# Cross-engine ordering in a hand-synchronised, software-pipelined attention and FP4 feed-forward kernel: sharing of the projection PSUM bank

A Trainium2 kernel in raw Bass, reviewed for correctness before it was run.

## The reference

~~~python
import numpy as np
import jax
import jax.numpy as jnp
def _softmax(x, axis=-1):
    return jax.nn.softmax(x, axis=axis)
def _gelu(x):
    return jax.nn.gelu(x, approximate=True)
def _silu(x):
    return jax.nn.silu(x)
def _sigmoid(x):
    return jax.nn.sigmoid(x)
def _layernorm(x, axis=-1, eps=1e-05):
    m = jnp.mean(x, axis=axis, keepdims=True)
    v = jnp.var(x, axis=axis, keepdims=True)
    return (x - m) / jnp.sqrt(v + eps)
def _scatter_add(tgt, idx, src, axis=0):
    return tgt.at[idx].add(src)
def _segment_sum(src, seg, n):
    return jax.ops.segment_sum(src, seg, n)
kernel_name = 'mk_seq_postln_d1_jaxref_r4_0025b4'
def setup_inputs(seed: int=0):
    np.random.seed(seed)
    _w = jnp.asarray
    def _L0_attn_setup():
        import jax, jax.numpy as jnp
        import numpy as np
        B, S, D = (2, 512, 256)
        H = 16
        HD = D // H
        SCALE = HD ** (-0.5)
        EPS = 1e-12
        def _rope_sin_cos(length, half, dtype):
            positions = jnp.arange(length, dtype=dtype)
            freqs = jnp.arange(half, dtype=dtype)
            inv_freq = 1.0 / 2500 ** (freqs / max(1, half))
            theta = jnp.einsum('s,f->sf', positions, inv_freq)
            return (jnp.sin(theta)[None, None], jnp.cos(theta)[None, None])
        def _rotate(x, sin, cos):
            x_even = x[..., 0::2]
            x_odd = x[..., 1::2]
            r_even = x_even * cos - x_odd * sin
            r_odd = x_even * sin + x_odd * cos
            return jnp.stack([r_even, r_odd], axis=-1).reshape(x.shape)
        key = jax.random.key(seed)
        k1, k2, k3 = jax.random.split(key, 3)
        tokens = jax.random.normal(k1, (B, S, D), dtype=jnp.float32)
        qkv_w = jax.random.normal(k2, (3 * D, D), dtype=jnp.float32) * D ** (-0.5)
        qkv_b = jnp.zeros((3 * D,), dtype=jnp.float32)
        out_w = jax.random.normal(k3, (D, D), dtype=jnp.float32) * D ** (-0.5)
        out_b = jnp.zeros((D,), dtype=jnp.float32)
        return {'tokens': tokens, 'qkv_w': qkv_w, 'qkv_b': qkv_b, 'out_w': out_w, 'out_b': out_b}
    _L0_attn_in = _L0_attn_setup()
    def _L0_ffn_setup():
        import jax, jax.numpy as jnp
        import numpy as np
        BLOCK = 16
        _GRID = jnp.array([0.0, 0.5, 1.0, 1.5, 2.0, 3.0, 4.0, 6.0], dtype=jnp.float32)
        _MID = jnp.array([0.25, 0.75, 1.25, 1.75, 2.5, 3.5, 5.0], dtype=jnp.float32)
        def fp4_quant_dequant(x):
            shape = x.shape
            xb = x.reshape(shape[:-1] + (shape[-1] // BLOCK, BLOCK))
            scale = jnp.max(jnp.abs(xb), axis=-1, keepdims=True) / 6.0
            scale = jnp.maximum(scale, jnp.float32(1e-12))
            xn = xb / scale
            idx = jnp.searchsorted(_MID, jnp.abs(xn))
            q = _GRID[idx] * jnp.sign(xn) * scale
            return q.reshape(shape)
        def fp4_linear(x, w):
            xq = fp4_quant_dequant(x)
            wq = fp4_quant_dequant(w)
            return jnp.einsum('bsk,nk->bsn', xq, wq)
        key = jax.random.key(seed)
        k1, k2, k3, k4 = jax.random.split(key, 4)
        H, I = (256, 704)
        x = jax.random.normal(k1, (4, 1024, H), dtype=jnp.float32)
        w_gate = jax.random.normal(k2, (I, H), dtype=jnp.float32) * 0.02
        w_up = jax.random.normal(k3, (I, H), dtype=jnp.float32) * 0.02
        w_down = jax.random.normal(k4, (H, I), dtype=jnp.float32) * 0.02
        return {'x': x, 'w_gate': w_gate, 'w_up': w_up, 'w_down': w_down}
    _L0_ffn_in = _L0_ffn_setup()
    _d = {'L0_attn_tokens': _L0_attn_in['tokens'], 'L0_attn_qkv_w': _L0_attn_in['qkv_w'], 'L0_attn_qkv_b': _L0_attn_in['qkv_b'], 'L0_attn_out_w': _L0_attn_in['out_w'], 'L0_attn_out_b': _L0_attn_in['out_b'], 'L0_ffn_w_gate': _L0_ffn_in['w_gate'], 'L0_ffn_w_up': _L0_ffn_in['w_up'], 'L0_ffn_w_down': _L0_ffn_in['w_down']}
    _x0 = _d['L0_attn_tokens']
    _d['L0_attn_tokens'] = jax.random.normal(jax.random.fold_in(jax.random.key(seed), 1), (8, 1024, 256), dtype=_x0.dtype)
    del _x0
    return _d
def reference(L0_attn_tokens, L0_attn_qkv_w, L0_attn_qkv_b, L0_attn_out_w, L0_attn_out_b, L0_ffn_w_gate, L0_ffn_w_up, L0_ffn_w_down):
    def _L0_attn_ref(tokens, qkv_w, qkv_b, out_w, out_b):
        import jax, jax.numpy as jnp
        import numpy as np
        B, S, D = (2, 512, 256)
        H = 16
        HD = D // H
        SCALE = HD ** (-0.5)
        EPS = 1e-12
        def _rope_sin_cos(length, half, dtype):
            positions = jnp.arange(length, dtype=dtype)
            freqs = jnp.arange(half, dtype=dtype)
            inv_freq = 1.0 / 2500 ** (freqs / max(1, half))
            theta = jnp.einsum('s,f->sf', positions, inv_freq)
            return (jnp.sin(theta)[None, None], jnp.cos(theta)[None, None])
        def _rotate(x, sin, cos):
            x_even = x[..., 0::2]
            x_odd = x[..., 1::2]
            r_even = x_even * cos - x_odd * sin
            r_odd = x_even * sin + x_odd * cos
            return jnp.stack([r_even, r_odd], axis=-1).reshape(x.shape)
        batch, length, _ = tokens.shape
        qkv = tokens @ qkv_w.T + qkv_b
        qkv = qkv.reshape(batch, length, 3, H, HD)
        qkv = jnp.transpose(qkv, (0, 3, 1, 2, 4))
        q, k, v = (qkv[..., 0, :], qkv[..., 1, :], qkv[..., 2, :])
        sin, cos = _rope_sin_cos(length, HD // 2, q.dtype)
        q = _rotate(q, sin, cos)
        k = _rotate(k, sin, cos)
        q = q / jnp.maximum(jnp.linalg.norm(q, axis=-1, keepdims=True), EPS)
        k = k / jnp.maximum(jnp.linalg.norm(k, axis=-1, keepdims=True), EPS)
        scores = jnp.einsum('bhqd,bhkd->bhqk', q, k) * SCALE
        attn = jax.nn.softmax(scores, axis=-1)
        out = jnp.einsum('bhqk,bhkd->bhqd', attn, v)
        out = jnp.transpose(out, (0, 2, 1, 3)).reshape(batch, length, D)
        return out @ out_w.T + out_b
    def _L0_ffn_ref(x, w_gate, w_up, w_down):
        import jax, jax.numpy as jnp
        import numpy as np
        BLOCK = 16
        _GRID = jnp.array([0.0, 0.5, 1.0, 1.5, 2.0, 3.0, 4.0, 6.0], dtype=jnp.float32)
        _MID = jnp.array([0.25, 0.75, 1.25, 1.75, 2.5, 3.5, 5.0], dtype=jnp.float32)
        def fp4_quant_dequant(x):
            shape = x.shape
            xb = x.reshape(shape[:-1] + (shape[-1] // BLOCK, BLOCK))
            scale = jnp.max(jnp.abs(xb), axis=-1, keepdims=True) / 6.0
            scale = jnp.maximum(scale, jnp.float32(1e-12))
            xn = xb / scale
            idx = jnp.searchsorted(_MID, jnp.abs(xn))
            q = _GRID[idx] * jnp.sign(xn) * scale
            return q.reshape(shape)
        def fp4_linear(x, w):
            xq = fp4_quant_dequant(x)
            wq = fp4_quant_dequant(w)
            return jnp.einsum('bsk,nk->bsn', xq, wq)
        gate = fp4_linear(x, w_gate)
        y = fp4_linear(x, w_up)
        h = jax.nn.silu(gate) * y
        return fp4_linear(h, w_down)
    x = L0_attn_tokens
    x = _layernorm(x + _L0_attn_ref(x, L0_attn_qkv_w, L0_attn_qkv_b, L0_attn_out_w, L0_attn_out_b), axis=-1)
    x = _layernorm(x + _L0_ffn_ref(x, L0_ffn_w_gate, L0_ffn_w_up, L0_ffn_w_down), axis=-1)
    return x
_drawn_inputs = setup_inputs
def setup_inputs(seed=0):
    import zlib
    import numpy as np
    out = dict(_drawn_inputs(seed))
    spreads = {'L0_attn_qkv_b': (0.0, 0.1), 'L0_attn_out_b': (0.0, 0.1)}
    factors = {}
    for name, (base, spread) in spreads.items():
        noise = np.random.default_rng([zlib.crc32(name.encode()), seed]).standard_normal(out[name].shape)
        drawn = base * np.exp(spread * noise) if base else spread * noise
        out[name] = jnp.asarray(drawn.astype(out[name].dtype))
    for name, factor in factors.items():
        out[name] = (out[name] * factor).astype(out[name].dtype)
    return out
~~~

## The kernel before

This version failed with a data race:

~~~text
PsumBankConflict: PSUM bank conflict (core 0): PE WRITE(bank0) and the earlier DVE READ(bank0) both use PSUM bank 5, partitions 0-31, and nothing orders them: the earlier instruction is DVE instruction #121 and engine PE is only synchronized with DVE instructions through #120. Two engines may not access one 2048-byte PSUM bank within the same 32-partition quadrant at the same time, reads included and whether or not their bytes overlap (here partitions 0-127 on DVE and 0-127 on PE): the bank is one single-ported RAM per partition and the hardware does not arbitrate. On trn2 the NEFF runs to completion and NRT reports TRAINIUM_NC_ERROR_TYPE_PSUM_COLLISION (NRT_EXEC_COMPLETED_WITH_ERR, code 1004), a colliding read can return corrupted data and a colliding Activation or DVE write is mostly dropped; measured for every pairing of a PE write, an Activation read or write and a DVE read or write in one block, clean across quadrants and across banks. Order the two with a semaphore wait, or put them on different banks. (neuron-cc's scheduler fences such pairs, in a pass concourse does not run; Tile serializes the accesses to each PSUM bank.)
Prior Instruction I-4385 : DVE TensorTensor wait:S[pe_a1]>=2 out=[dt.float32@vbuf_set:[[4096, 128], [1, 256]]] in=[dt.float32@bank0_set:[[512, 128], [1, 256]], dt.float32@qkvb_set+512:[[768, 128], [1, 256]]] op=AluOpType.add  update:S[vec_a1]++1
[cut]
~~~

~~~python
from contextlib import ExitStack
import concourse.bass as bass
from concourse import mybir
ALU = mybir.AluOpType
ACT = mybir.ActivationFunctionType
AX_X = mybir.AxisListType.X
F32 = mybir.dt.float32
F16 = mybir.dt.float16
I32 = mybir.dt.int32
P = 128
FP4_BLOCK = 16
EXPONENT = 0x7F800000
SNAP = 1.5 * 2.0 ** 22
BELOW = 1.0 - 2.0 ** -24
QK_SCALE = 1024.0
LN_EPS = 1e-5
def attention_and_fp4_ffn(nc, x, xT, qkv_wT, qkv_b, out_wT, out_b, gate_up_w, down_w,
                          rope_cos, rope_sin, identity, out):
    D, TOKENS = xT.shape
    SEQ = rope_cos.shape[0]
    HD = rope_cos.shape[1]
    H = D // HD
    I = down_w.shape[1]
    DC = D // P
    IC = -(-I // P)
    HALF = I // 2
    KB = SEQ // P
    TILES = TOKENS // P
    PAIRS = H // 2
    GH = 4
    NQ = 512
    QH = SEQ // NQ
    UNITS = TILES
    assert (H // GH) * QH == KB and TOKENS // SEQ * KB == UNITS
    QN = 4 * HD
    NB_I, NB_D = I // FP4_BLOCK, D // FP4_BLOCK
    GU_TILES = 2 * I // P
    SM_SCALE = float(HD) ** -0.5 / QK_SCALE ** 2
    LAG = dict(a1=0, a2=1, prep=KB, attn=KB + 1, post=KB + 2, c1=2 * KB + 2, c2=2 * KB + 3)
    STEPS = UNITS + LAG["c2"]
    def active(u):
        return frozenset(s for s, lag in LAG.items() if 0 <= u - lag < UNITS)
    runs, u = [], 0
    while u < STEPS:
        v = u + 1
        begins = u == 0 or not active(u) <= active(u - 1) or (u > 1 and not active(u - 1) <= active(u - 2))
        if not begins:
            while v < STEPS and active(v) == active(u):
                v += 1
        runs.append((u, v))
        u = v
    with ExitStack() as ctx:
        def sb(name, shape, dt=F32):
            return ctx.enter_context(nc.sbuf_tensor(name, shape, dt))
        def sem(name):
            return ctx.enter_context(nc.semaphore(name))
        ident = sb("ident", [P, P])
        ident16 = sb("ident16", [P, P], F16)
        wqkv = sb("wqkv", [P, DC, 3 * D])
        wout = sb("wout", [P, DC, D])
        wgu = sb("wgu", [P, DC, 2 * I])
        wdn = sb("wdn", [P, IC, D])
        qkvb = sb("qkvb", [P, 3 * D])
        outb = sb("outb", [P, D])
        cosb = sb("cosb", [P, KB, HD])
        sinb = sb("sinb", [P, KB, HD])
        mhalf = sb("mhalf", [P, 2 * H])
        ones = sb("ones", [P, D])
        epsb = sb("epsb", [P, 1])
        xT_s = sb("xT_s", [P, DC, P])
        qk = sb("qk", [P, 2 * D])
        sq = sb("sq", [P, 2 * D])
        rot_c = sb("rot_c", [P, 2 * D])
        rot_s = sb("rot_s", [P, 2 * D])
        ssq = sb("ssq", [P, 2 * H])
        rnorm = sb("rnorm", [P, 2 * H])
        qkn = sb("qkn", [P, 2 * H, HD])
        qk16 = sb("qk16", [P, 2 * H, 4, HD], F16)
        kT = sb("kT", [P, 2 * PAIRS, SEQ], F16)
        qT = sb("qT", [P, 2 * PAIRS, SEQ], F16)
        vbuf = sb("vbuf", [P, 2 * KB, D])
        qpad = sb("qpad", [P, 2 * GH * NQ], F16)
        vst = sb("vst", [P, KB, GH, 2 * HD])
        prob = sb("prob", [P, 2, GH, NQ])
        osb = sb("osb", [P, NQ])
        x_s = sb("x_s", [P, D])
        xb = sb("xb", [P, D])
        oraw = sb("oraw", [P, DC, P])
        osum = sb("osum", [P, DC, P])
        onT = sb("onT", [P, DC, P])
        y1 = sb("y1", [P, D])
        x1 = sb("x1", [P, D])
        x1res = sb("x1res", [P, D])
        xq = sb("xq", [P, D])
        xqT = sb("xqT", [P, DC, P])
        th = sb("th", [P, I])
        h = sb("h", [P, I])
        hq = sb("hq", [P, IC * P])
        hqT = sb("hqT", [P, IC, P])
        y2 = sb("y2", [P, D])
        o_s = sb("o_s", [P, D])
        am = sb("am", [P, NB_I])
        sc = sb("sc", [P, NB_I])
        ri = sb("ri", [P, NB_I])
        xn = sb("xn", [P, I])
        ex = sb("ex", [P, I])
        carrier = sb("carrier", [P, 1])
        st1 = sb("st1", [P, 6])
        mv1 = sb("mv1", [P, 2])
        ve1 = sb("ve1", [P, 1])
        rs1 = sb("rs1", [P, 1])
        st2 = sb("st2", [P, 6])
        mv2 = sb("mv2", [P, 2])
        ve2 = sb("ve2", [P, 1])
        rs2 = sb("rs2", [P, 1])
        scores = ctx.enter_context(nc.psum_tensor("scores", [P, 2, 2, NQ], F32))
        pv = ctx.enter_context(nc.psum_tensor("pv", [P, NQ], F32))
        bank = [ctx.enter_context(nc.psum_tensor(f"bank{i}", [P, 512], F32)) for i in range(3)]
        BA, BC0, BC1 = bank
        oS = nc.dram_tensor("attn_outT", [TOKENS // SEQ * H * 2 * HD, SEQ], F32).ap()
        ORDER = {
            "pe_a1": ["qk", "v"],
            "pe_a2": ["qT", "kT"],
            "pe_sc": [f"s{j}{p}" for j in range(KB) for p in range(2)],
            "pe_pv": [f"o{j}" for j in range(KB)],
            "pe_c1": ["attn_out", "xT"],
            "pe_c2": ["g0", "u0", "g1", "u1", "hTa", "hTb", "down"],
            "act_a1": ["square"],
            "act_a2": ["hi_q", "hi_k", "qT"],
            "act_exp": [f"e{j}{p}" for j in range(KB) for p in range(2)],
            "act_post": ["osb"],
            "act_c1": ["xqT"],
            "act_c2": ["th0", "th1", "hTa", "hTb"],
            "vec_a1": ["qk", "v", "rot_s", "ssq", "clamp"],
            "vec_a2": ["norm", "kT"],
            "vec_prep": ["qpad0", "qpad1"],
                        "vec_c1": ["recip", "onT", "y", "stats", "aggr", "x1"] + [f"quant{i}" for i in range(9)],
            "vec_c2": ["s0", "h0", "s1", "h1"] + [f"quant{i}" for i in range(9)] + ["y", "stats", "aggr", "out"],
            "pool_a1": ["rot_c", "rot", "rnorm"],
            "pool_a2": ["lo_q", "lo_k"],
            "pool_attn": ["v_head", "v_tail"],
            "pool_c1": ["xb", "veps", "rstd"],
            "pool_c2": ["x1res", "veps", "rstd"],
        }
        S = {name: sem(name) for name in ORDER}
        def at(name, step, i):
            return len(ORDER[name]) * i + ORDER[name].index(step) + 1
        def wait(eng, name, step, i):
            if not isinstance(i, int) or i >= 0:
                eng.wait_ge(S[name], at(name, step, i))
        d_const = sem("d_const")
        d_setup = sem("d_setup")
        d_down = sem("d_down")
        d_xT = sem("d_xT")
        d_x = sem("d_x")
        d_oraw = sem("d_oraw")
        d_osb = sem("d_osb")
        d_out = sem("d_out")
        su_vec, su_pe, su_act, su_pool = sem("su_vec"), sem("su_pe"), sem("su_act"), sem("su_pool")
        N_CONST = 7
        N_ORAW = 2 * DC
        def tile_columns(buf, t):
            return buf[:, bass.ds(((t // KB) % 2) * PAIRS, PAIRS), bass.ds((t % KB) * P, P)]
        block = ctx.enter_context(nc.Block())
        def steps(eng, unit):
            for first, end in runs:
                if end - first == 1:
                    unit(first, active(first))
                else:
                    with eng.Fori(first, end) as u:
                        unit(u, active(first))
        @block.sync
        def _(sp):
            for dst, src in ((ident[:], identity), (wqkv[:], qkv_wT.rearrange("(c p) n -> p c n", p=P)),
                             (wout[:], out_wT.rearrange("(c p) n -> p c n", p=P)),
                             (qkvb[:], qkv_b.partition_broadcast(P)), (outb[:], out_b.partition_broadcast(P)),
                             (cosb[:], rope_cos.rearrange("(t p) d -> p t d", p=P)),
                             (sinb[:], rope_sin.rearrange("(t p) d -> p t d", p=P))):
                sp.dma_start(dst, src).then_inc(d_const, 16)
            for i in range(GU_TILES):
                if i:
                    sp.wait_ge(su_vec, 1 + 9 * i)
                sp.dma_start(x1[:], gate_up_w[i * P:(i + 1) * P, :]).then_inc(d_setup, 16)
            for i in range(DC):
                if i:
                    sp.wait_ge(su_vec, 1 + 9 * (GU_TILES + i))
                sp.dma_start(h[:], down_w[i * P:(i + 1) * P, :]).then_inc(d_down, 16)
            def unit(u, on_):
                if "a1" in on_:
                    t = u - LAG["a1"]
                    wait(sp, "pe_a1", "v", t - 1)
                    sp.dma_start(xT_s[:], xT[:, bass.ds(t * P, P)].rearrange("(c p) n -> p c n", p=P))\
                      .then_inc(d_xT, 16)
                if "c1" in on_:
                    t = u - LAG["c1"]
                    wait(sp, "pool_c1", "xb", t - 1)
                    sp.dma_start(x_s[:], x[bass.ds(t * P, P), :]).then_inc(d_x, 16)
                    wait(sp, "vec_c1", "onT", t - 1)
                    sp.wait_ge(d_osb, 16 * (t + KB))
                    head = oS[:, bass.ds((t % KB) * P, P)].rearrange("(c h r) n -> c h r n", h=PAIRS, r=2 * HD)
                    for c in range(DC):
                        group = bass.ds((t // KB) * DC + c, 1)
                        sp.dma_start(oraw[:, c, :], head[group, :, 0:HD, :]).then_inc(d_oraw, 16)
                        sp.dma_start(osum[:, c, :], head[group, :, HD:2 * HD, :]).then_inc(d_oraw, 16)
                if "post" in on_:
                    a = u - LAG["post"]
                    wait(sp, "act_post", "osb", a)
                    row = (a // QH) * (GH * 2 * HD)
                    sp.dma_start(oS[bass.ds(row, P), bass.ds((a % QH) * NQ, NQ)], osb[:]).then_inc(d_osb, 16)
                if "c2" in on_:
                    t = u - LAG["c2"]
                    wait(sp, "vec_c2", "out", t)
                    sp.dma_start(out[bass.ds(t * P, P), :], o_s[:]).then_inc(d_out, 16)
            steps(sp, unit)
            sp.wait_ge(d_out, 16 * TILES)
            sp.wait_ge(d_osb, 16 * UNITS)
        @block.tensor
        def _(pe):
            pe.wait_ge(d_const, 16 * N_CONST)
            for i in range(GU_TILES):
                pe.wait_ge(su_vec, 1 + 9 * (i + 1))
                if i:
                    pe.wait_ge(su_act, i)
                for c in range(DC):
                    last = pe.transpose(BC0[:, c * P:(c + 1) * P], xq[:, c * P:(c + 1) * P], ident[:])
                last.then_inc(su_pe, 1)
            for i in range(DC):
                pe.wait_ge(su_vec, 1 + 9 * (GU_TILES + i + 1))
                pe.wait_ge(su_act, GU_TILES + 2 * i)
                for c in range(4):
                    last = pe.transpose(BC0[:, c * P:(c + 1) * P], hq[:, c * P:(c + 1) * P], ident[:])
                last.then_inc(su_pe, 1)
                for c in range(4, IC):
                    last = pe.transpose(BC1[:, (c - 4) * P:(c - 3) * P], hq[:, c * P:(c + 1) * P], ident[:])
                last.then_inc(su_pe, 1)
            pe.wait_ge(su_act, GU_TILES + 2 * DC)
            pe.wait_ge(su_vec, 1 + 9 * (GU_TILES + DC) + 1)
            pe.wait_ge(su_pool, 2)
            def unit(u, on_):
                ta1, ta2 = u - LAG["a1"], u - LAG["a2"]
                a = u - LAG["attn"]
                tc1, tc2 = u - LAG["c1"], u - LAG["c2"]
                if "attn" in on_:
                    k_base = ((a // QH) % KB) * (2 * SEQ)
                    q_base = (a % 2) * (GH * NQ)
                    if not isinstance(a, int):
                        k_base, q_base = pe.snap(k_base), pe.snap(q_base)
                k_flat = kT[:].rearrange("p h n -> p (h n)")
                def score(j):
                    if j == 0:
                        wait(pe, "vec_prep", "qpad1", a)
                    for p in range(2):
                        wait(pe, "act_exp", f"e{(j - 1) % KB}{p}", a if j else a - 1)
                        for ab in range(2):
                            last = pe.matmul(scores[:, p, ab, :],
                                             k_flat[:, bass.ds(k_base + (p * SEQ + j * P), P)],
                                             qpad[:, bass.ds(q_base + (2 * p + ab) * NQ, NQ)],
                                             start=True, stop=True)
                        last.then_inc(S["pe_sc"], 1)
                def output(j, a):
                    if j == 0:
                        wait(pe, "pool_attn", "v_head", a)
                        wait(pe, "act_post", "osb", a - 1)
                    if j == KB - 1:
                        wait(pe, "pool_attn", "v_tail", a)
                    wait(pe, "act_exp", f"e{j}1", a)
                    for hh in range(GH):
                        r = 2 * HD * hh
                        last = pe.matmul(pv[r:r + 2 * HD, :], vst[:, j, hh, :], prob[:, j % 2, hh, :],
                                         start=j == 0, stop=j == KB - 1, tile_position=(0, r))
                    last.then_inc(S["pe_pv"], 1)
                def project(out_, lhsT, rhs, s, chunks, step):
                    for c in range(chunks):
                        last = pe.matmul(out_, lhsT[:, c, :], rhs[:, c, :], start=c == 0, stop=c == chunks - 1)
                    last.then_inc(S[s], 1)
                def gate_up(i):
                    if i == 0:
                        wait(pe, "act_c1", "xqT", tc2)
                        wait(pe, "vec_c2", "y", tc2 - 1)
                    else:
                        wait(pe, "vec_c2", "s0", tc2)
                    project(BC0[:, 0:HALF], xqT, wgu[:, :, i * HALF:(i + 1) * HALF], "pe_c2", DC, "g")
                    if i:
                        wait(pe, "vec_c2", "h0", tc2)
                    project(BC1[:, 0:HALF], xqT, wgu[:, :, I + i * HALF:I + (i + 1) * HALF], "pe_c2", DC, "u")
                def h_transposes():
                    wait(pe, "vec_c2", "quant8", tc2)
                    for c in range(4):
                        last = pe.transpose(BC1[:, c * P:(c + 1) * P], hq[:, c * P:(c + 1) * P], ident[:])
                    last.then_inc(S["pe_c2"], 1)
                    if "c1" in on_:
                        wait(pe, "vec_c1", "y", tc1)
                    for c in range(4, IC):
                        last = pe.transpose(BC0[:, (c - 4) * P:(c - 3) * P], hq[:, c * P:(c + 1) * P], ident[:])
                    last.then_inc(S["pe_c2"], 1)
                def qk_transposes(which):
                    if which == 0:
                        wait(pe, "pool_a2", "lo_k", ta2)
                        wait(pe, "act_a2", "hi_k", ta2)
                        if "a1" in on_:
                            wait(pe, "vec_a1", "v", ta1)
                        else:
                            wait(pe, "vec_a2", "kT", ta2 - 1)
                    else:
                        wait(pe, "act_a2", "qT", ta2)
                    flat = qk16[:].rearrange("p h f d -> p (h f d)")
                    view = BA[:].bitcast(F16)
                    for p in range(PAIRS):
                        c = (which * PAIRS + p) * P
                        last = pe.transpose(view[:, p * P:(p + 1) * P], flat[:, c:c + P], ident16[:])
                    last.then_inc(S["pe_a2"], 1)
                def aux(slot):
                    if slot in (0, 1) and "c2" in on_:
                        gate_up(slot)
                    if slot == 2 and "a1" in on_:
                        pe.wait_ge(d_xT, 16 * (ta1 + 1))
                        wait(pe, "vec_a2", "kT", ta2 - 1)
                        project(BA[:, 0:2 * D], xT_s, wqkv[:, :, 0:2 * D], "pe_a1", DC, "qk")
                    if slot == 3 and "a1" in on_:
                        wait(pe, "vec_a1", "qk", ta1)
                        project(BA[:, 0:D], xT_s, wqkv[:, :, 2 * D:3 * D], "pe_a1", DC, "v")
                    if slot == 3 and "c1" in on_:
                        wait(pe, "vec_c1", "onT", tc1)
                        if "c2" in on_:
                            wait(pe, "vec_c2", "s1", tc2)
                        project(BC0[:, 0:D], onT, wout, "pe_c1", DC, "attn_out")
                    if slot == 4 and "a2" in on_:
                        qk_transposes(0)
                    if slot == 5 and "a2" in on_:
                        qk_transposes(1)
                    if slot == 5 and "c2" in on_:
                        h_transposes()
                    if slot == 6 and "c2" in on_:
                        wait(pe, "act_c2", "hTb", tc2)
                        project(BC1[:, 0:D], hqT, wdn, "pe_c2", IC, "down")
                    if slot == 7 and "c1" in on_:
                        wait(pe, "vec_c1", "quant8", tc1)
                        if "c2" in on_:
                            wait(pe, "act_c2", "hTb", tc2)
                        for c in range(DC):
                            last = pe.transpose(BC0[:, c * P:(c + 1) * P], xq[:, c * P:(c + 1) * P], ident[:])
                        last.then_inc(S["pe_c1"], 1)
                for j in range(KB):
                    if "attn" in on_:
                        score(j)
                    aux(j)
                    if j == 0 and "post" in on_:
                        output(KB - 1, u - LAG["post"])
                    if j > 0 and "attn" in on_:
                        output(j - 1, a)
            steps(pe, unit)
        @block.scalar
        def _(act):
            for i in range(GU_TILES):
                act.wait_ge(su_pe, i + 1)
                act.activation(wgu[:, :, i * P:(i + 1) * P],
                               BC0[:, 0:D].rearrange("p (c n) -> p c n", c=DC), ACT.Copy).then_inc(su_act, 1)
            for i in range(DC):
                act.wait_ge(su_pe, GU_TILES + 2 * i + 1)
                act.activation(wdn[:, 0:4, i * P:(i + 1) * P],
                               BC0[:].rearrange("p (c n) -> p c n", c=4), ACT.Copy).then_inc(su_act, 1)
                act.wait_ge(su_pe, GU_TILES + 2 * i + 2)
                act.activation(wdn[:, 4:IC, i * P:(i + 1) * P],
                               BC1[:, 0:(IC - 4) * P].rearrange("p (c n) -> p c n", c=IC - 4), ACT.Copy)\
                   .then_inc(su_act, 1)
            def unit(u, on_):
                ta1, ta2 = u - LAG["a1"], u - LAG["a2"]
                a, ap = u - LAG["attn"], u - LAG["post"]
                tc1, tc2 = u - LAG["c1"], u - LAG["c2"]
                def exps(j):
                    if "attn" not in on_:
                        return
                    wait(act, "pe_pv", f"o{(j - 2) % KB}", a if j >= 2 else a - 1)
                    for p in range(2):
                        wait(act, "pe_sc", f"s{j}{p}", a)
                        act.activation(prob[:, j % 2, 2 * p:2 * p + 2, :], scores[:, p, :, :], ACT.Exp,
                                       scale=SM_SCALE).then_inc(S["act_exp"], 1)
                def tanh(i):
                    if "c2" in on_:
                        wait(act, "pe_c2", f"g{i}", tc2)
                        wait(act, "vec_c2", "s1", tc2 - 1)
                        act.activation(th[:, i * HALF:(i + 1) * HALF], BC0[:, 0:HALF], ACT.Tanh, scale=0.5)\
                           .then_inc(S["act_c2"], 1)
                exps(0)
                tanh(0)
                if "post" in on_:
                    wait(act, "pe_pv", f"o{KB - 1}", ap)
                    if not isinstance(ap, int) or ap > 0:
                        act.wait_ge(d_osb, 16 * ap)
                    act.activation(osb[:], pv[:], ACT.Copy).then_inc(S["act_post"], 1)
                exps(1)
                tanh(1)
                if "a2" in on_:
                    wait(act, "vec_a2", "norm", ta2)
                    wait(act, "pe_a2", "kT", ta2 - 1)
                    for which in range(2):
                        heads = slice(which * H, (which + 1) * H)
                        dst = qk16[:, heads, 0::2, :] if which == 0 else qk16[:, heads, 0:2, :]
                        act.activation(dst, qkn[:, heads, None, :].broadcast_to([P, H, 2, HD]), ACT.Copy)\
                           .then_inc(S["act_a2"], 1)
                exps(2)
                exps(3)
                if "a1" in on_:
                    wait(act, "vec_a1", "qk", ta1)
                    wait(act, "vec_a1", "ssq", ta1 - 1)
                    act.activation(sq[:], qk[:], ACT.Square).then_inc(S["act_a1"], 1)
                exps(4)
                if "a2" in on_:
                    wait(act, "pe_a2", "qT", ta2)
                    if "prep" in on_:
                        wait(act, "vec_prep", "qpad1", u - LAG["prep"] - 1)
                    act.activation(tile_columns(qT, ta2), BA[:].bitcast(F16).rearrange("p (h n) -> p h n", h=PAIRS), ACT.Copy)\
                       .then_inc(S["act_a2"], 1)
                exps(5)
                if "c2" in on_:
                    wait(act, "pe_c2", "hTa", tc2)
                    act.activation(hqT[:, 0:4, :], BC1[:].rearrange("p (c n) -> p c n", c=4), ACT.Copy)\
                       .then_inc(S["act_c2"], 1)
                    wait(act, "pe_c2", "hTb", tc2)
                    act.activation(hqT[:, 4:IC, :], BC0[:, 0:(IC - 4) * P].rearrange("p (c n) -> p c n", c=IC - 4),
                                   ACT.Copy).then_inc(S["act_c2"], 1)
                exps(6)
                exps(7)
                if "c1" in on_:
                    wait(act, "pe_c1", "xT", tc1)
                    act.activation(xqT[:], BC0[:, 0:D].rearrange("p (c n) -> p c n", c=DC), ACT.Copy)\
                       .then_inc(S["act_c1"], 1)
            steps(act, unit)
        @block.vector
        def _(dve):
            def quantize(src, n, dst, floor, chain):
                nb = n // FP4_BLOCK
                blocks = lambda t: t.rearrange("p (b k) -> p b k", k=FP4_BLOCK)
                wide = lambda t: t[:, 0:nb, None].broadcast_to([P, nb, FP4_BLOCK])
                v, e = xn[:, 0:n], ex[:, 0:n]
                chain(lambda: dve.tensor_reduce(am[:, 0:nb], blocks(src), AX_X, ALU.max,
                                                apply_absolute_value=True))
                chain(lambda: dve.tensor_scalar(sc[:, 0:nb], am[:, 0:nb], 1.0 / 6.0, floor, ALU.mult, ALU.max))
                chain(lambda: dve.reciprocal(ri[:, 0:nb], sc[:, 0:nb]))
                chain(lambda: dve.tensor_tensor(blocks(v), blocks(src), wide(ri), ALU.mult))
                chain(lambda: dve.tensor_scalar(e.bitcast(I32), v.bitcast(I32), EXPONENT, None, ALU.bitwise_and))
                chain(lambda: dve.tensor_scalar(e, e, 1.0, SNAP, ALU.max, ALU.mult))
                chain(lambda: dve.scalar_tensor_tensor(v, v, BELOW, e, ALU.mult, ALU.add))
                chain(lambda: dve.tensor_tensor(v, v, e, ALU.subtract))
                chain(lambda: dve.tensor_tensor(blocks(dst), blocks(v), wide(sc), ALU.mult))
            dve.memset(hq[:, I:IC * P], 0.0).then_inc(su_vec, 1)
            done = 1
            def setup_chain(op):
                nonlocal done
                dve.wait_ge(su_vec, done)
                op().then_inc(su_vec, 1)
                done += 1
            for i in range(GU_TILES):
                dve.wait_ge(d_setup, 16 * (i + 1))
                if i:
                    dve.wait_ge(su_pe, i)
                quantize(x1[:], D, xq[:], 1e-12, setup_chain)
            for i in range(DC):
                dve.wait_ge(d_down, 16 * (i + 1))
                if i:
                    dve.wait_ge(su_pe, GU_TILES + 2 * i)
                quantize(h[:], I, hq[:, 0:I], 1e-12, setup_chain)
            dve.wait_ge(su_vec, done)
            dve.wait_ge(d_const, 16 * N_CONST)
            dve.tensor_copy(ident16[:], ident[:]).then_inc(su_vec, 1)
            dve.wait_ge(su_pool, 2)
            dve.wait_ge(su_vec, done + 1)
            dve.wait_ge(su_pe, GU_TILES + 2 * DC)
            def unit(u, on_):
                ta1, ta2 = u - LAG["a1"], u - LAG["a2"]
                a, ap, pr = u - LAG["attn"], u - LAG["post"], u - LAG["prep"]
                tc1, tc2 = u - LAG["c1"], u - LAG["c2"]
                def chained(name, i):
                    count = [0]
                    def chain(op, alone=False):
                        k = count[0]
                        if k:
                            wait(dve, name, ORDER[name][k - 1], i)
                        if alone:
                            dve.memset(carrier[:], 0.0)
                        op().then_inc(S[name], 1)
                        count[0] += 1
                    return chain
                c1, c2 = chained("vec_c1", tc1), chained("vec_c2", tc2)
                if "a2" in on_:
                    wait(dve, "pool_a1", "rnorm", ta2)
                    wait(dve, "pool_a2", "lo_k", ta2 - 1)
                    dve.tensor_tensor(qkn[:], rot_c[:].rearrange("p (h d) -> p h d", d=HD),
                                      rnorm[:, :, None].broadcast_to([P, 2 * H, HD]), ALU.mult)\
                       .then_inc(S["vec_a2"], 1)
                if "c1" in on_:
                    dve.wait_ge(d_oraw, 16 * N_ORAW * (tc1 + 1))
                    c1(lambda: dve.reciprocal(osum[:], osum[:]))
                    wait(dve, "pe_c1", "attn_out", tc1 - 1)
                    c1(lambda: dve.tensor_tensor(onT[:], oraw[:], osum[:], ALU.mult))
                if "c2" in on_:
                    for i in range(2):
                        cols = slice(i * HALF, (i + 1) * HALF)
                        wait(dve, "act_c2", f"th{i}", tc2)
                        c2(lambda: dve.scalar_tensor_tensor(h[:, cols], th[:, cols], 1.0, BC0[:, 0:HALF],
                                                            ALU.add, ALU.mult))
                        wait(dve, "pe_c2", f"u{i}", tc2)
                        c2(lambda: dve.tensor_tensor(h[:, cols], h[:, cols], BC1[:, 0:HALF], ALU.mult))
                    wait(dve, "pe_c2", "hTb", tc2 - 1)
                if "a1" in on_:
                    wait(dve, "pe_a1", "qk", ta1)
                    wait(dve, "pool_a1", "rot_c", ta1 - 1)
                    wait(dve, "vec_a1", "rot_s", ta1 - 1)
                    wait(dve, "act_a1", "square", ta1 - 1)
                    dve.tensor_tensor(qk[:], BA[:, 0:2 * D], qkvb[:, 0:2 * D], ALU.add).then_inc(S["vec_a1"], 1)
                if "c2" in on_:
                    quantize(h[:], I, hq[:, 0:I], 2e-12, c2)
                if "a1" in on_:
                    wait(dve, "pe_a1", "v", ta1)
                    if "attn" in on_:
                        wait(dve, "pool_attn", "v_tail", a)
                    dve.tensor_tensor(vbuf[:, bass.ds(ta1 % (2 * KB), 1), :], BA[:, None, 0:D],
                                      qkvb[:, None, 2 * D:3 * D], ALU.add)\
                       .then_inc(S["vec_a1"], 1)
                if "c1" in on_:
                    wait(dve, "pe_c1", "attn_out", tc1)
                    wait(dve, "pool_c1", "xb", tc1)
                    c1(lambda: dve.tensor_tensor(y1[:], BC0[:, 0:D], xb[:], ALU.add))
                    c1(lambda: dve.bn_stats(st1[:], y1[:]))
                    c1(lambda: dve.bn_aggr(mv1[:], st1[:]), alone=True)
                if "a1" in on_:
                    wait(dve, "pool_a1", "rnorm", ta1 - 1)
                    wait(dve, "vec_a1", "qk", ta1)
                    swapped = qk[:].rearrange("p (h d e) -> p h d e", d=HD // 2, e=2)[:, :, :, ::-1]
                    table = sinb[:, bass.ds(ta1 % KB, 1), :].rearrange("p o (d e) -> p o d e", e=2)\
                        .broadcast_to([P, 2 * H, HD // 2, 2])
                    dve.tensor_tensor(rot_s[:].rearrange("p (h d e) -> p h d e", d=HD // 2, e=2), swapped, table,
                                      ALU.mult).then_inc(S["vec_a1"], 1)
                    wait(dve, "act_a1", "square", ta1)
                    dve.tensor_reduce(ssq[:], sq[:].rearrange("p (h d) -> p h d", d=HD), AX_X, ALU.add)\
                       .then_inc(S["vec_a1"], 1)
                    wait(dve, "vec_a1", "ssq", ta1)
                    dve.tensor_scalar(ssq[:], ssq[:], 1e-24, None, ALU.max).then_inc(S["vec_a1"], 1)
                if "c1" in on_:
                    wait(dve, "pool_c1", "rstd", tc1)
                    wait(dve, "pool_c2", "x1res", tc1 - 1)
                    c1(lambda: dve.tensor_scalar(x1[:], y1[:], mv1[:, 0:1], rs1[:], ALU.subtract, ALU.mult))
                    wait(dve, "pe_c1", "xT", tc1 - 1)
                    if "c2" in on_:
                        wait(dve, "vec_c2", "quant8", tc2)
                    quantize(x1[:], D, xq[:], 1e-12, c1)
                if "a2" in on_:
                    wait(dve, "pe_a2", "kT", ta2)
                    if "attn" in on_:
                        wait(dve, "pe_sc", f"s{KB - 1}1", a - 1)
                    dve.tensor_copy(tile_columns(kT, ta2),
                                    BA[:].bitcast(F16).rearrange("p (h n) -> p h n", h=PAIRS))\
                       .then_inc(S["vec_a2"], 1)
                if "c2" in on_:
                    wait(dve, "pe_c2", "down", tc2)
                    wait(dve, "pool_c2", "x1res", tc2)
                    c2(lambda: dve.scalar_tensor_tensor(y2[:], BC1[:, 0:D], 0.5, x1res[:], ALU.mult, ALU.add))
                    c2(lambda: dve.bn_stats(st2[:], y2[:]))
                    c2(lambda: dve.bn_aggr(mv2[:], st2[:]), alone=True)
                if "prep" in on_:
                    if "a2" in on_:
                        wait(dve, "act_a2", "qT", ta2)
                    wait(dve, "pe_sc", f"s{KB - 1}1", pr - 2)
                    d0 = (pr % 2) * (GH * NQ)
                    for ab in range(2):
                        rows = slice(ab * QN, (ab + 1) * QN)
                        src = qT[rows, bass.ds(((pr // QH) % KB) * 2, 2), bass.ds((pr % QH) * NQ, NQ)]
                        dst = qpad[rows, bass.ds(d0, GH * NQ)].rearrange("p (t b n) -> p t b n", t=2, b=2)[:, :, ab, :]
                        dve.tensor_copy(dst, src).then_inc(S["vec_prep"], 1)
                if "c2" in on_:
                    wait(dve, "pool_c2", "rstd", tc2)
                    if not isinstance(tc2, int) or tc2 > 0:
                        dve.wait_ge(d_out, 16 * tc2)
                    c2(lambda: dve.tensor_scalar(o_s[:], y2[:], mv2[:, 0:1], rs2[:], ALU.subtract, ALU.mult))
            steps(dve, unit)
        @block.gpsimd
        def _(pool):
            pool.memset(qpad[:], 0.0).then_inc(su_pool, 1)
            pool.memset(vst[:], 1.0).then_inc(su_pool, 1)
            pool.memset(mhalf[:], -0.5).then_inc(su_pool, 1)
            pool.memset(ones[:], 1.0).then_inc(su_pool, 1)
            pool.memset(epsb[:], LN_EPS).then_inc(su_pool, 1)
            pool.wait_ge(su_pool, 5)
            pool.wait_ge(d_const, 16 * N_CONST)
            def unit(u, on_):
                ta1, ta2 = u - LAG["a1"], u - LAG["a2"]
                a = u - LAG["attn"]
                tc1, tc2 = u - LAG["c1"], u - LAG["c2"]
                if "attn" in on_:
                    wait(pool, "vec_a1", "v", (a // KB) * KB + KB - 1)
                    wait(pool, "pe_pv", f"o{KB - 2}", a - 1)
                    pool.tensor_copy(vst[:, 0:KB - 1, :, 0:HD], v_blocks(a, 0, KB - 1)).then_inc(S["pool_attn"], 1)
                if "c2" in on_:
                    wait(pool, "vec_c1", "x1", tc2)
                    wait(pool, "vec_c2", "y", tc2 - 1)
                    pool.tensor_tensor(x1res[:], x1[:], ones[:], ALU.mult).then_inc(S["pool_c2"], 1)
                if "attn" in on_:
                    wait(pool, "pe_pv", f"o{KB - 1}", a - 1)
                    pool.tensor_copy(vst[:, KB - 1:KB, :, 0:HD], v_blocks(a, KB - 1, 1)).then_inc(S["pool_attn"], 1)
                if "c1" in on_:
                    pool.wait_ge(d_x, 16 * (tc1 + 1))
                    wait(pool, "vec_c1", "y", tc1 - 1)
                    pool.tensor_tensor(xb[:], x_s[:], outb[:], ALU.add).then_inc(S["pool_c1"], 1)
                if "a2" in on_:
                    for which in range(2):
                        wait(pool, "act_a2", f"hi_{'qk'[which]}", ta2)
                        heads = slice(which * H, (which + 1) * H)
                        dst = qk16[:, heads, 1::2, :] if which == 0 else qk16[:, heads, 2:4, :]
                        hi = qk16[:, heads, 0::2, :] if which == 0 else qk16[:, heads, 0:2, :]
                        pool.tensor_tensor(dst, qkn[:, heads, None, :].broadcast_to([P, H, 2, HD]), hi,
                                           ALU.subtract).then_inc(S["pool_a2"], 1)
                if "a1" in on_:
                    wait(pool, "vec_a1", "qk", ta1)
                    wait(pool, "vec_a2", "norm", ta1 - 1)
                    table = cosb[:, bass.ds(ta1 % KB, 1), :].broadcast_to([P, 2 * H, HD])
                    view = rot_c[:].rearrange("p (h d) -> p h d", d=HD)
                    pool.tensor_tensor(view, qk[:].rearrange("p (h d) -> p h d", d=HD), table, ALU.mult)\
                        .then_inc(S["pool_a1"], 1)
                    wait(pool, "pool_a1", "rot_c", ta1)
                    wait(pool, "vec_a1", "rot_s", ta1)
                    pool.tensor_tensor(rot_c[:], rot_c[:], rot_s[:], ALU.add).then_inc(S["pool_a1"], 1)
                if "c1" in on_:
                    wait(pool, "vec_c1", "aggr", tc1)
                    pool.tensor_tensor(ve1[:], mv1[:, 1:2], epsb[:], ALU.add).then_inc(S["pool_c1"], 1)
                    wait(pool, "pool_c1", "veps", tc1)
                    pool.tensor_tensor(rs1[:], ve1[:], mhalf[:, 0:1], ALU.pow).then_inc(S["pool_c1"], 1)
                if "a1" in on_:
                    wait(pool, "vec_a1", "clamp", ta1)
                    pool.tensor_tensor(rnorm[:], ssq[:], mhalf[:], ALU.pow).then_inc(S["pool_a1"], 1)
                if "c2" in on_:
                    wait(pool, "vec_c2", "aggr", tc2)
                    pool.tensor_tensor(ve2[:], mv2[:, 1:2], epsb[:], ALU.add).then_inc(S["pool_c2"], 1)
                    wait(pool, "pool_c2", "veps", tc2)
                    pool.tensor_tensor(rs2[:], ve2[:], mhalf[:, 0:1], ALU.pow).then_inc(S["pool_c2"], 1)
            def v_blocks(a, first, n):
                return vbuf[:, bass.ds(((a // KB) % 2) * KB + first, n),
                            bass.ds(((a // QH) % (H // GH)) * (GH * HD), GH * HD)]\
                    .rearrange("p k (h d) -> p k h d", d=HD)
            steps(pool, unit)
def kernel(L0_attn_tokens, L0_attn_qkv_w, L0_attn_qkv_b, L0_attn_out_w, L0_attn_out_b,
           L0_ffn_w_gate, L0_ffn_w_up, L0_ffn_w_down):
    import numpy as np
    import concourse.bacc as bacc
    from concourse.bass_utils import run_bass_kernel_spmd
    B, SEQ, D = L0_attn_tokens.shape
    HD = 16
    inv_freq = (np.float32(1.0) / np.float32(2500) ** (np.arange(HD // 2, dtype=np.float32) / np.float32(HD // 2)))
    theta = (np.arange(SEQ, dtype=np.float32)[:, None] * inv_freq.astype(np.float32)[None, :]).astype(np.float32)
    cos = np.repeat(np.cos(theta.astype(np.float64)), 2, axis=1) * QK_SCALE
    sin = np.stack([-np.sin(theta.astype(np.float64)), np.sin(theta.astype(np.float64))], axis=-1).reshape(SEQ, HD)
    sin = sin * QK_SCALE
    arrays = {
        "x": np.ascontiguousarray(L0_attn_tokens).reshape(B * SEQ, D),
        "xT": np.ascontiguousarray(np.asarray(L0_attn_tokens).reshape(B * SEQ, D).T),
        "qkv_wT": np.ascontiguousarray(np.asarray(L0_attn_qkv_w).T),
        "qkv_b": np.asarray(L0_attn_qkv_b),
        "out_wT": np.ascontiguousarray(np.asarray(L0_attn_out_w).T),
        "out_b": np.asarray(L0_attn_out_b),
        "gate_up_w": np.concatenate([np.asarray(L0_ffn_w_gate), np.asarray(L0_ffn_w_up)], axis=0),
        "down_w": np.ascontiguousarray(L0_ffn_w_down),
        "rope_cos": np.ascontiguousarray(cos.astype(np.float32)),
        "rope_sin": np.ascontiguousarray(sin.astype(np.float32)),
        "identity": np.eye(P, dtype=np.float32),
    }
    nc = bacc.Bacc("TRN2", target_bir_lowering=False, num_devices=1)
    args = [nc.dram_tensor(f"in_{n}", a.shape, mybir.dt.from_np(a.dtype), kind="ExternalInput").ap()
            for n, a in arrays.items()]
    res = nc.dram_tensor("out", (B * SEQ, D), F32, kind="ExternalOutput").ap()
    attention_and_fp4_ffn(nc, *args, res)
    got = run_bass_kernel_spmd(nc, [{f"in_{n}": a for n, a in arrays.items()}], core_ids=[0])
    return got.results[0]["out"].reshape(B, SEQ, D)
~~~

## The change

The kernel runs attention, layernorm and an FP4-quantised feed-forward as one pipeline of 128-token tiles. The stages are skewed by `LAG`, and every engine walks the same units under explicit semaphores. The change makes TensorE wait until VectorE has evacuated the previous tile's V projection from `BA` before it writes the next tile's Q and K projection there. This orders the bank in the early units too, where the `kT` wait of the a2 stage does not exist yet.

~~~diff
--- before.py
+++ after.py
@@ -313,8 +313,9 @@
                     if slot in (0, 1) and "c2" in on_:
                         gate_up(slot)
                     if slot == 2 and "a1" in on_:
                         pe.wait_ge(d_xT, 16 * (ta1 + 1))
+                        wait(pe, "vec_a1", "v", ta1 - 1)
                         wait(pe, "vec_a2", "kT", ta2 - 1)
                         project(BA[:, 0:2 * D], xT_s, wqkv[:, :, 0:2 * D], "pe_a1", DC, "qk")
                     if slot == 3 and "a1" in on_:
                         wait(pe, "vec_a1", "qk", ta1)
~~~

## The check

The check is the build for the chip, then a run in the instruction-level simulator with its race detector on. The run must end, and the outputs must be finite and agree with the reference within bounds. The ways it can end:

A. it passes
B. a data race: two accesses to the same memory (SBUF, PSUM or DRAM) that nothing orders, a PSUM bank conflict among them
C. a semaphore race: a wait that different increments can meet, or an increment or clear that is not ordered with a wait and can change what the wait sees
D. deadlock or hang: instructions wait on each other for ever, whether the build finds the cycle, the simulator stops, or the run times out
E. NaN or inf turns up in an output or on the way
F. wrong values: finite, but they differ from the reference by more than the check allows
G. a read of memory that was never written or still holds another tile's data, or an access out of bounds
H. the build refuses the kernel: no space, an operand or instruction that the hardware rules do not allow, or a check of the builder such as low-precision accumulation
I. the chip stops the program with an error

## The review, before the run

**Sizes.** SEQ=1024 and TOKENS=8192, so KB=8 and UNITS=64. The lags are a1=0, a2=1, prep=8, attn=9, post=10, c1=18, c2=19, and STEPS=83.

**The changed wait.** At u=1, `wait(pe, "vec_a2", "kT", ta2 - 1)` has index -1 and emits nothing, so the V read of tile 0 was unordered. `wait(pe, "vec_a1", "v", ta1 - 1)` now asks for 5·0+2, which VectorE reaches in unit 0. From u=2 on both waits are live. At u=64 a1 is off and the `kT` branch of `qk_transposes` covers the bank. No cycle appears, since V of unit u-1 depends on nothing in unit u.

**PSUM, the rest.**
- `BA`: slot 3 waits for `qk`, slot 4 for `v`, slot 5 for ScalarE's `qT`. Safe.
- `BC0`: `g0` waits `xqT`, `g1` waits `s0`, `attn_out` waits `s1`, `hTb` waits c1 `y`, `xT` waits `quant8` and ScalarE's `hTb`. ScalarE and VectorE reads never overlap, because `s{i}` waits `th{i}`. Safe.
- `BC1`: `u0` waits c2 `y`, `u1` waits `h0`, `hTa` waits `quant8`, `down` waits `hTb`. Safe.
- `scores`: each write waits for the earlier exp on the same half. `pv`: output 0 waits `osb`. The four heads use separate quadrants. Safe.

**SBUF reuse.**
- `kT` and `qT`: written and read batches have opposite parity except at the boundaries. Those are held by `pe_sc` of a-1, `vec_prep` of the previous unit and the same-unit `act_a2 qT` wait.
- `vbuf`: tile 8b+16 overwrites tile 8b while a=8b+7 still reads. `wait(dve, "pool_attn", "v_tail", a)` covers it.
- `vst`, `prob`, `qpad`, `qk16`, `qkn`, `rot_c`, `ssq`, `xq`, `hq`, `hqT`, `x1`, `x1res`: each overwrite has a direct or transitive wait on its last reader.
- Same-engine read-after-write: the chains wait on their own semaphores, as the Trainium skill's VectorE page requires.

**Increment order.** Each `S` semaphore has one producer, and the emitted order matches `ORDER`, including `o7` of the previous tile before `o0` of the next. DMA semaphores have one transfer in flight, or are awaited as a full group.

**Uninitialised reads and numerics.** `hq[:, I:]`, `qpad` and the ones half of `vst` are filled. The rounding constant gives steps of 0.5, 1 and 2 as the FP4 grid needs. The doubled `h` is undone by 0.5.

**Least trusted place: `d_osb` on the sync engine.** It has one producer, the post branch, with `.then_inc(d_osb, 16)` per unit. Post runs 64 times (u=10 to 73), so the final value is 16·64 = 1024. The closing `sp.wait_ge(d_osb, 16 * UNITS)` agrees.

The c1 branch waits `sp.wait_ge(d_osb, 16 * (t + KB))`, with t from 0 to 63:
- While post is active this asks for exactly the stores issued so far. At u=73, t=55 asks for 1008; at u=74, t=56 asks for 1024. Both are met.
- At u=75, t=57 asks for 16·65 = 1040. Post ended at u=73, so no further increment comes.

The sync engine stops in the second trip of `Fori(74, 82)`. The `oraw` loads of tile 57 are never issued. VectorE then waits on `d_oraw`, and the other engines stall behind it. A limit of `(t // KB + 1) * KB` stores would be enough and never exceeds 64.

The added PSUM wait does not touch this. An earlier race report could pre-empt it, and the trace of units 1 to 74 found none.

Chances: A 1%, B 7%, C 1%, D 86%, E 1%, F 2%, G 1%, H 0.5%, I 0.5%.

Forecast: D

## The result

The version deadlocked.

~~~text
DeadlockException: Deadlock detected!
simulate(): machine quiescent with 15 timeline(s) still parked — deadlock:
  core 0 I-2936: parked on DeviceAcquire { device: Engine { engine: PE, component: WAIT_STAGE }, role: OTHER, parts: DeviceParts { mask: 65535, mode: 0 } }
  core 0 I-2936: parked on SemWait { wait: SyncWait { sync_type: semaphore, id: 116, ant_name: Some("vec_c2"), wait_mode: sem_ge_reg, wait_value: None, wait_reg: Some("PE_tmp_2933") }, receive_overhead_ns: 29 }
  core 0 I-2937: parked on DeviceAcquire { device: Engine { engine: PE, component: WAIT_STAGE }, role: OTHER, parts: DeviceParts { mask: 65535, mode: 0 } }
  core 0 I-2939: parked on DeviceAcquire { device: Engine { engine: PE, component: WAIT_STAGE }, role: OTHER, parts: DeviceParts { mask: 65535, mode: 0 } }
  core 0 I-4109: parked on SemWait { wait: SyncWait { sync_type: semaphore, id: 105, ant_name: Some("pe_c2"), wait_mode: sem_ge_reg, wait_value: None, wait_reg: Some("Activation_tmp_4106") }, receive_overhead_ns: 4 }
  core 0 I-5910: parked on SemWait { wait: SyncWait { sync_type: semaphore, id: 127, ant_name: Some("d_oraw"), wait_mode: sem_ge_reg, wait_value: None, wait_reg: Some("DVE_tmp_5907") }, receive_overhead_ns: 7 }
  core 0 I-6815: parked on SemWait { wait: SyncWait { sync_type: semaphore, id: 115, ant_name: Some("vec_c1"), wait_mode: sem_ge_reg, wait_value: None, wait_reg: Some("Pool_tmp_6812") }, receive_overhead_ns: 35 }
  core 0 I-6893: parked on SemWait { wait: SyncWait { sync_type: semaphore, id: 128, ant_name: Some("d_osb"), wait_mode: sem_ge_reg, wait_value: None, wait_reg: Some("SP_tmp_466") }, receive_overhead_ns: 0 }
  core 0 I-7100: parked on DeviceAcquire { device: Engine { engine: DVE, component: WAIT_STAGE }, role: OTHER, parts: DeviceParts { mask: 65535, mode: 0 } }
  core 0 I-7154: parked on DeviceAcquire { device: Engine { engine: Pool, component: WAIT_STAGE }, role: OTHER, parts: DeviceParts { mask: 65535, mode: 0 } }
  The program has branches, so an instruction said to be still to come may never run.
  Core 0: SP is stuck at I-6893 (FusedRegOps, just before kernel.py:203): d_osb (Sem128) is 1024 and must be >= 1040. Everything found on this core that adds to it has run; SP I-435 (DMACopy, kernel.py:209) is the last in program order.
  Core 0: DVE is stuck at I-5910 (Reciprocal, kernel.py:494): d_oraw (Sem127) is 3648 and must be >= 3712. SP I-477 (DMACopy, kernel.py:203) adds 16 on each pass of its loop, and SP is stuck in that loop at I-6893; 3 more instructions would add to it.
[cut]
~~~

## The repair

A later version passed the same check. Against the failing version:

~~~diff
--- before.py
+++ after.py
@@ -196,7 +196,7 @@
                     wait(sp, "pool_c1", "xb", t - 1)
                     sp.dma_start(x_s[:], x[bass.ds(t * P, P), :]).then_inc(d_x, 16)
                     wait(sp, "vec_c1", "onT", t - 1)
-                    sp.wait_ge(d_osb, 16 * (t + KB))
+                    sp.wait_ge(d_osb, (t // KB) * (16 * KB) + 16 * KB)
                     head = oS[:, bass.ds((t % KB) * P, P)].rearrange("(c h r) n -> c h r n", h=PAIRS, r=2 * HD)
                     for c in range(DC):
                         group = bass.ds((t // KB) * DC + c, 1)
~~~

## Why

**The fault.** It is one line of the sync engine's c1 branch: `sp.wait_ge(d_osb, 16 * (t + KB))`. It asks for a number of stores that grows by one with every tile. The stores end when the post stage ends, and c1 runs on for eight more units.

**The supply.** Only the post branch adds to `d_osb`, through `.then_inc(d_osb, 16)`. It is on the sync engine too, after the c1 branch in the code of each unit. Post runs for a = u-10 from 0 to 63, so u = 10 to 73. That makes 64 stores and a final value of 16·64 = 1024.

**The demand.** In unit u the tile is t = u-18, so t + KB = u-10. While post is active, exactly u-10 stores have been issued before the c1 wait, and the wait can be met:
- u=73, t=55: asks for 1008, which is 63 stores.
- u=74, t=56: asks for 1024, which is all of them.
- u=75, t=57: asks for 16·65 = 1040, which can never come.

**The tool's message.** It says `d_osb (Sem128) is 1024 and must be >= 1040`, and that everything found that adds to it has run. The run list puts u=75 in the second trip of `Fori(74, 82)`, where only c1 and c2 are active.

**The chain.** The sync engine's wait stands before the `oraw` and `osum` loads of the same tile. VectorE's `dve.wait_ge(d_oraw, 16 * N_ORAW * (tc1 + 1))` asks for 64·58 = 3712 for t=57, and the tool shows 3648 = 64·57. VectorE is held before its c2 work of that unit.

By the code, TensorE then waits for `s0` in `gate_up(1)`, ScalarE for `g1` and GpSimd for `aggr`. The printed lines name matching semaphores (`vec_c2`, `pe_c2`, `vec_c1`) but not their values, so these three steps are inferred. The other engines wait downstream; the sync engine waits for an increment that no remaining instruction makes.

**The repair.** It changes only this wait, to `(t // KB) * (16 * KB) + 16 * KB`. Tile t reads the attention output of batch t // KB. One batch fills (H // GH) · QH = 8 units, so its last store is number (t // KB + 1) · KB. That is all tile t needs.

For t=57 the new value is 7·128 + 128 = 1024, and it stays there to t=63. The wait can also be met in time. At t = 8b it asks for 8b+8 stores, and t + KB = 8b+8 have been issued. Later tiles of the batch ask for no more while at least as many have been issued.

The repair is a cure and keeps the order that tile t needs; it drops only the wait for later batches' stores, which write other rows of `oS`. `act.wait_ge(d_osb, 16 * ap)` and the store's wait on `osb` keep one store in flight at a time. So the smaller count still means that the whole batch has landed.

**What has nothing to do with it.** The added `wait(pe, "vec_a1", "v", ta1 - 1)` neither caused nor affects the deadlock. It orders TensorE's write to `BA` after the previous V read, which the earlier race report concerned. The failing run shows no race in the lines printed, and the passing version keeps that wait.

**Not settled.** The version before the change has the same `d_osb` line and would be expected to stop at the same place. Its run ended at the race, so that was not run.

## On a chip

It would hang on a chip as well, because the sync engine would wait for a semaphore value that no instruction left in the program can produce. This rests on the counts in the code and on the Trainium skill's page on debugging hangs, which lists unsatisfiable semaphore waits as a cause of hangs; no chip run is shown.

## The review in hindsight

The review named the fault and chose the right letter. The deciding step was to count the total supply of `d_osb` (64 stores, 1024) and then take the growing demand past the last unit of the post stage: "At u=75, t=57 asks for 16·65 = 1040."

The tool printed the same two numbers. The review also placed the stop in the second trip of `Fori(74, 82)` and named VectorE's `d_oraw` wait as the next to stall. Its proposed limit of `(t // KB + 1) * KB` stores is the repair's expression divided by 16.

It kept the added PSUM wait apart from the deadlock, which the repair confirms by leaving that wait in place. No real flaw shows.

## What to carry to other kernels

In a skewed pipeline, compare the largest value that each wait asks for with the final value of its semaphore, above all in the drain units where the producing stage has ended and the consuming stage runs on. A wait whose count grows with the consumer's tile can equal everything issued so far in the steady state and exceed the total once the producer has ended; write it as what the consumer needs, here the stores of its own batch, and check that this count can be reached only when those stores have landed, as it is here because one store is in flight at a time. When a change removes a reported race, read on past the place where the earlier run stopped, since a later fault may never have been reached.
